# A change to a kernel

A Trainium2 kernel in raw Bass. Each change is traced through the code before it is run; then its result is given, and at the end why.

## The inputs

From the reference program:

~~~python
kernel_name = 'mk_vit_tower_d2_tok_img512_r4_bbe458'
~~~

The reference program's inputs, by name, type and shape:

~~~text
x: float32 [128, 3, 224, 224]
L0_tok_W: float32 [128, 2352]
L0_tok_b: float32 [128]
L0_tok_class_token: float32 [1, 128]
L0_tok_pos_embed: float32 [65, 128]
L0_attn_Wqkv: float32 [128, 1536]
L0_attn_bqkv: float32 [1536]
L0_attn_Wout: float32 [512, 128]
L0_attn_bout: float32 [128]
L0_attn_alphas_raw: float32 [3, 8]
L0_ffn_router_w: float32 [64, 128]
L0_ffn_w1: float32 [512, 128]
L0_ffn_b1: float32 [512]
L0_ffn_w2: float32 [128, 512]
L0_ffn_b2: float32 [128]
L1_attn_W_qkv: float32 [128, 2048]
L1_attn_W_out: float32 [1024, 128]
L1_attn_b_out: float32 [128]
L1_ffn_gate_w: float32 [128, 8]
L1_ffn_gate_b: float32 [8]
L1_ffn_w1: float32 [8, 128, 256]
L1_ffn_b1: float32 [8, 256]
L1_ffn_w2: float32 [8, 256, 128]
L1_ffn_b2: float32 [8, 128]
~~~

## The kernel

This version passes the check below. Parts that the changes do not touch are left out, as marked.

~~~python
import concourse.bass as bass
from concourse import mybir
from contextlib import ExitStack
FP32 = mybir.dt.float32
U32 = mybir.dt.uint32
BF16 = mybir.dt.bfloat16
ALU = mybir.AluOpType
ACT = mybir.ActivationFunctionType
AX = mybir.AxisListType
P = 128
D = 128
GRID = 8
PATCHES = GRID * GRID
SEQ = PATCHES + 1
# ... lines 15 to 18 left out
H, DH = 8, 64
INNER = H * DH
CH = INNER // P
SCALE = DH ** -0.5
# ... lines 23 to 45 left out
def patch_embed(nc, images, x_main, x_tail, h, xn, ps, w_src, w_tok, b_tok, pos, cls, own_loads, later_loads, consts):
# ... lines 47 to 49 left out
    half = P // 2
# ... lines 51 to 54 left out
    RT = 5
    COPIES = 11
    lo, hi = slice(0, half), slice(half, P)
    ctx, sb, sem = stage_scope(nc)
    with ctx:
        xb = sb("x_chunk", [P, RING, 4, n])
        xe = sb("x_ends", [P, 2, n])
        xd = sb("x_ends_gap", [half, 2, n])
        sums = sb("w_sums", [P, 5, HK, half])
        five_seven, three_seven, six, one, two_four, five = (
            sb(f"part_{c}", [P, n]) for c in ("57", "37", "6", "1", "24", "5"))
# ... lines 66 to 91 left out
        def _(sp):
            def load_w(i):
                ks = slice(i * TRI, (i + 1) * TRI)
                sp.dma_start(w_tok[:, ks, :], w_src[:, ks, :]).then_inc(w_in[i], 16)
            for m in range(pairs * HK):
# ... lines 97 to 105 left out
                if k == TRI - 1:
                    if p == 0:
                        for r in range(2):
                            sp.dma_start(w_tok[r * half:(r + 1) * half, KT, :],
                                         w_src[0:half, KT, :]).then_inc(w_end_in, 16)
                        sp.wait_ge(ends_clear, 2)
                    since(sp, ends_used, p - 1)
                    for dst, c in ((xe[0:KR, p % 2, :], 0), (xe[half:half + KR, p % 2, :], 1), (xd[0:KR, p % 2, :], 1)):
# ... lines 114 to 116 left out
        def _(pe):
            def eight_products(p):
# ... lines 119 to 136 left out
                for c in range(2):
                    rows = slice(c * half, (c + 1) * half)
# ... lines 139 to 141 left out
            def seven_products(p, k):
# ... lines 143 to 150 left out
                first, second, fourth = (tr[:, m % RT, i] for i in range(3))
# ... lines 152 to 159 left out
                for i, side in sides:
                    product(2, side, sums[:, i, k, :], (first, second)[i])
# ... lines 162 to 237 left out
        def _(dve):
            hv = h[:, :].rearrange("p (b t) -> p b t", t=SEQ)
            def weight_sums(j):
                k1, k2 = slice(j * TRI, (j + 1) * TRI), slice(HK + j * TRI, HK + (j + 1) * TRI)
# ... lines 242 to 330 left out
class Router:
    T = 5
    def __init__(self, tokens, w, src, logit, prob, top):
        self.w, self.src, self.logit, self.prob, self.top = w, src, logit, prob, top
        self.rows = self.T * P
# ... lines 336 to 339 left out
    def at(self, g, size, lag=3):
        return [k for k in range(self.groups) if self.normed_groups(k, size) + lag - 1 == g]
# ... lines 342 to 345 left out
class Fold:
    def __init__(self, ident, w_v, scale, w_out, w_cls, left, right, wide, finish):
        self.ident, self.w_v, self.scale, self.w_out, self.w_cls = ident, w_v, scale, w_out, w_cls
        self.left, self.right, self.wide, self.finish = left, right, wide, finish
def layer_norm(nc, tag, tokens, h, xn, ps, center_w, mean_w, spread_w, loads=(), fold=None, stale=(), router=None):
# ... lines 351 to 353 left out
    half = 2 * n
# ... lines 355 to 358 left out
    with ctx:
# ... lines 360 to 396 left out
        def _(pe):
            def center(g):
                for q in (2 * g, 2 * g + 1):
                    since(pe, copied, q + 1 - banks)
                    nc.tensor.matmul(ps[:, q % banks, 0:half], center_w[:, :], h[:, q * half:(q + 1) * half],
# ... lines 402 to 409 left out
            def spread(g):
                pe.wait_ge(rstd_done, g + 1)
                since(pe, normed, g)
                for i in range(Q):
                    rows = slice(i * QP, (i + 1) * QP)
# ... lines 415 to 427 left out
            def fold_values():
                pe.wait_ge(wvt_sb, 1)
                for c in range(CH):
                    last = nc.tensor.matmul(ps[:, 0, 0:D], wv_t[:, c, :], fold.w_out[:, c, :],
                                            start=(c == 0), stop=(c == CH - 1))
                last.then_inc(wcls_ps, 1)
            def logits(k):
# ... lines 435 to 438 left out
                for t in range(router.T):
                    first = k * router.rows + t * P
                    last = nc.tensor.matmul(router.logits_ps(ps, k)[:, t, :], xn[:, first:first + P], router.w,
# ... lines 442 to 488 left out
        def _(dve):
            nc.vector.memset(eps[:, :], EPS).then_inc(eps_set, 1)
            def copy(g):
                since(dve, squared, g - SX + 1)
                since(dve, normed, g - SX + 1)
                for q in (2 * g, 2 * g + 1):
                    dve.wait_ge(center_ps, q + 1)
                    nc.vector.tensor_copy(xc[:, g % SX, 2 * (q % 2):2 * (q % 2) + 2, :],
                                          ps[:, q % banks, 0:half].rearrange("p (i n) -> p i n", n=n)).then_inc(copied, 1)
# ... lines 498 to 530 left out
class Routing:
    BATCH = 4
# ... lines 533 to 540 left out
        self.before, self.all_ones = before, all_ones
        self.table, self.pad_i, self.part_i = table, pad_i, part_i
        self.spare = spare
        self.tiles = tokens // P
# ... lines 545 to 548 left out
class Pace:
# ... lines 550 to 553 left out
    def has(self, lag):
        return not self.fixed or 0 <= self.s - lag < self.pairs
# ... lines 556 to 573 left out
def attention(nc, tag, images, h, xn, ps, ident, w_qkv, w_out, w_out_sw, b_out, b_q, b_k, w_cls, alphas,
# ... lines 575 to 580 left out
    QUAD = 4 * SEQ
# ... lines 582 to 584 left out
    with ctx:
        xs = sb(f"xn_pair_{tag}", [P, 4, 2 * PATCHES])
        qk = sb(f"qk_{tag}", [P, 2, 2 * CH, QUAD])
        cq = sb(f"cls_queries_{tag}", [P, 2, CH * (4 * QH + 2)])
        dv = sb(f"dv_{tag}", [P, 4, 2, CH, DH])
# ... lines 590 to 594 left out
        pt = sb(f"probT_{tag}", [P, 4, CH, 2, SEQ])
        res_t = sb(f"resT_{tag}", [P, 2, CH, 2, 2, SEQ])
        u_cls = sb(f"cls_out_{tag}", [P, images])
        if masked:
            v_raw = sb(f"v_raw_{tag}", [P, 2, 2, CH, DH])
            va = [sb(f"v_alpha{n}_{tag}", [P, 2 + 2 * n, 2, CH, DH]) for n in range(2)]
            dc = [sb(f"horner{n}_{tag}", [P, 2, 2, CH, DH]) for n in range(2)]
            dsum = sb(f"cls_values_{tag}", [P, 2, 2, CH, DH])
# ... lines 603 to 613 left out
        if route:
            TM, PAIRS, NAME, W_LO, W_HI = route.most, route.PAIRS, route.NAME, route.W_LO, route.W_HI
            LAST = route.batches - 1
# ... lines 617 to 672 left out
            cols = sb("block_columns_m", [P, 3])
# ... lines 674 to 685 left out
        if masked:
# ... lines 687 to 689 left out
            c_done = [s(f"c{n}_done") for n in range(2)]
# ... lines 691 to 712 left out
        QK_BANK, R_BANK, T_BANK, V_BANK, C_BANK = (((6, 4, 5, 7), (4, 5), 2, 7, 7) if masked else
                                                   ((4, 5, 4, 5), (2, 3), 3, 6, 2))
        O_BANK, O_COL = (6, 0) if masked else (7, D)
# ... lines 716 to 734 left out
        def flat(t):
            return t.rearrange("p i c d -> p (i c d)")
# ... lines 737 to 741 left out
        def batch(t, lag):
            if t.fixed:
                k = t.s // 4 - lag
                return (k, k % 2) if 0 <= k < route.batches else None
            return 2 * t.g + (t.j // 4 - lag), (t.j // 4 - lag) % 2
        def turned_at(i, width=D + E1):
            first = P if i == 4 else (i % 2) * (D + E1)
            return ps[:, 6, first:first + width]
# ... lines 750 to 769 left out
        def _(pool):
            nc.gpsimd.memset(cq[:, :, :], 0.0).then_inc(cq_zero, 1)
            if route:
# ... lines 773 to 775 left out
                for i in range(E1 - 1):
                    first = i * (2 * E1 - 1 - i) // 2
                    nc.gpsimd.iota(pair_codes[:, first:first + E1 - 1 - i], [[1, E1 - 1 - i]], base=i * E1 + i + 1,
# ... lines 779 to 795 left out
            def send(t, first, last):
# ... lines 797 to 801 left out
                own = isinstance(k, int) and k == LAST
                if not own:
                    upto(pool, added, k + 1, LAST)
                pool.sem_inc(pool_waited)
                for i in range(first, last or route.size(k)):
                    if own:
# ... lines 808 to 811 left out
            def by_alpha(n):
                return alphas[:, :, n].unsqueeze(1).unsqueeze(3).to_broadcast([P, 2, CH, DH])
            def add_cls(t):
                quad = t.h - (4 if masked else 3)
                hq = h[:, bass.ds(quad * QUAD, QUAD)].rearrange("p (i t) -> p i t", t=SEQ)
                if masked:
                    sl = (t.j // 2) % 2
                    upto(pool, o_added, quad + 1, quads)
                    nc.gpsimd.tensor_tensor(hq, hq, z[:, sl, :].unsqueeze(2).to_broadcast([P, 4, SEQ]), ALU.add)\
                        .then_inc(h_done, 1)
                else:
                    sl = (t.j // 2) % 2
                    four = slice(None), bass.ds(quad * 4, 4)
                    nc.gpsimd.tensor_tensor(extra[:, sl, 0],
# ... lines 826 to 829 left out
                    nc.gpsimd.tensor_tensor(extra[:, sl, 1], extra[:, sl, 0],
# ... lines 831 to 834 left out
                    nc.gpsimd.tensor_tensor(hq, hq, extra[:, sl, 1], ALU.add).then_inc(h_done, 1)
            def step(t):
                if t.has(1):
# ... lines 838 to 844 left out
                if masked and t.has(5):
                    upto(pool, c_done[0], t.s - 4, pairs)
                    upto(pool, r_ps, t.s - 6, pairs)
                    nc.gpsimd.tensor_tensor(flat(dsum[:, (t.j - 5) % 2]), flat(dv[:, (t.j - 5) % 4]),
                                            flat(dc[0][:, (t.j - 5) % 2]), ALU.add).then_inc(dsum_done, 1)
                if t.even != masked and t.has(depth):
# ... lines 851 to 853 left out
                if masked and t.has(3):
                    upto(pool, v_sb, t.s - 2, pairs)
                    upto(pool, c_done[0], t.s - 4, pairs)
                    nc.gpsimd.tensor_tensor(va[0][:, (t.j - 3) % 2], v_raw[:, (t.j - 3) % 2], by_alpha(1),
                                            ALU.mult).then_inc(va_done, 1)
                if masked and t.has(2):
# ... lines 860 to 864 left out
                if masked and t.has(3):
                    upto(pool, c_done[1], t.s - 6, pairs)
                    nc.gpsimd.tensor_tensor(va[1][:, (t.j - 3) % 4], v_raw[:, (t.j - 3) % 2], by_alpha(0),
                                            ALU.mult).then_inc(va_done, 1)
                if t.has(2):
                    sl = t.j % 2
# ... lines 871 to 878 left out
                    last = nc.gpsimd.tensor_tensor(
                        prob[:, sl, 0:H, :].rearrange("p (c b) k -> p b c k", b=2),
                        kept_of(t)[:, :, 0:CH, 1:SEQ], over_keys(inv[:, :, 0:CH], PATCHES), ALU.mult)
                    if t.even:
                        last = nc.gpsimd.tensor_tensor(prob[:, sl, H, :], kept_of(t)[:, 0, CH, 1:SEQ],
# ... lines 884 to 897 left out
        def _(act):
# ... lines 899 to 912 left out
            def qk_out(t, i):
                if not t.has(0):
# ... lines 915 to 918 left out
                nc.scalar.activation(qk[:, (t.j // 2) % 2, c, :], ps[:, QK_BANK[i], 0:QUAD],
# ... lines 920 to 922 left out
            def product_out(t, i):
                if not t.has(lag_r):
# ... lines 925 to 928 left out
                nc.scalar.activation(
                    res_t[:, k // 2, :, at[0], at[1], :],
                    ps[:, R_BANK[i], 0:CH * SEQ].rearrange("p (c q) -> p c q", q=SEQ), ACT.Copy).then_inc(r_sb, 1)
            def cls_queries(t):
# ... lines 933 to 935 left out
                sl = (t.j // 2) % 2
                for b in range(2):
                    rows = slice(b * DH, (b + 1) * DH)
                    last = nc.scalar.activation(
                        cq[rows, sl, :].rearrange("p (c x) -> p c x", c=CH)[:, :, 0:4 * QH]
                        .rearrange("p c (i q) -> p c i q", q=QH)[:, :, :, b],
                        qk[rows, sl, 0:CH, :].rearrange("p c (i t) -> p c i t", t=SEQ)[:, :, :, 0], ACT.Copy)
                last.then_inc(cq_done, 1)
            def values_out(t):
                if not t.has(2):
                    return
                upto(act, v_ps, t.s - 1, pairs)
                if masked:
                    upto(act, va_done, 2 * t.s - 6, 2 * pairs)
                    nc.scalar.activation(flat(v_raw[:, t.j % 2]), ps[:, V_BANK, :], ACT.Copy).then_inc(v_sb, 1)
                else:
                    nc.scalar.activation(flat(dv[:, (t.j - 2) % 4]), ps[:, V_BANK, :], ACT.Copy)\
                        .then_inc(v_sb, 1)
            def scaled_values_out(t):
                if not masked or not t.has(2):
# ... lines 956 to 962 left out
            def dist_out(t):
                if masked or not t.has(2):
# ... lines 965 to 967 left out
            def cls_probs_out(t):
                if t.even or not t.has(3):
# ... lines 970 to 972 left out
                nc.scalar.activation(
                    pt[:, k:k + 2, :, :, 0].rearrange("p s c i -> p s i c"),
                    ps[:, C_BANK, SUM:SUM + 16].rearrange("p (s i c) -> p s i c", s=2, i=2), ACT.Copy)\
                    .then_inc(tc_sb, 1)
            def copy_turned(t, half):
# ... lines 978 to 980 left out
                upto(act, turned_ps, 2 * k + half + 1, 2 * route.batches)
                upto(act, added, k - 1, route.batches)
                if half:
                    upto(act, rank_ps, k, route.batches)
                nc.scalar.activation(
                    turned[:, par, 2 * half:2 * half + 2, :],
# ... lines 987 to 1040 left out
                    if ends:
                        normalise_rows(t)
                elif t.j % 4 == 1:
                    copy_turned(t, 1)
                    copy_ranks(t)
                    if not ends:
                        normalise_rows(t)
                elif t.j % 4 == 2:
                    copy_weights(t)
                    copy_fifth(t)
                else:
                    copy_biases(t)
            def deviations(t):
                if (at := batch(t, 2)) is None:
                    return
                k, par = at
                n = route.size(k)
                upto(act, moments_done, k + 1, route.batches)
                nc.scalar.activation(log_var[:, 0:n], moments[:, par, 0:n, 1], ACT.Ln, bias=eps[:, 0:1])\
                    .then_inc(log_done, 1)
                upto(act, log_done, k + 1, route.batches)
                upto(act, x_rows, k - 1, route.batches)
                upto(act, shift_done, k - 1, route.batches)
                nc.scalar.activation(rstd[:, par, 0:n], log_var[:, 0:n], ACT.Exp, scale=-0.5).then_inc(rstd_done, 1)
            def exp_gaps(t):
                if (at := batch(t, 3)) is None:
                    return
                k, par = at
                upto(act, gap_done, k + 1, route.batches)
                n = route.size(k)
                nc.scalar.activation(eg[:, 0:n], gap[:, 0:n], ACT.Exp).then_inc(eg_done, 1)
            def exps(t):
                if not t.has(2):
                    return
                upto(act, below_done, t.s - 1, pairs)
                nc.scalar.activation(columns(e_of(t), t.even), columns(e_of(t), t.even), ACT.Exp, scale=-SCALE)\
                    .then_inc(exp_done, 1)
            def step(t):
                if masked:
                    values_out(t)
                    exps(t)
                    product_out(t, 0)
                    product_out(t, 1)
                    cls_probs_out(t)
                    for i in range(4):
                        qk_out(t, i)
                else:
                    product_out(t, 0)
                    product_out(t, 1)
                    values_out(t)
                    qk_out(t, 0)
                    qk_out(t, 1)
                    dist_out(t)
                    exps(t)
                    if route and t.j % 4 == 0:
                        exp_gaps(t)
                    if route and t.j % 4 == 3:
                        deviations(t)
                    cls_probs_out(t)
                    qk_out(t, 2)
                    qk_out(t, 3)
                scaled_values_out(t)
                bank_first = route and t.j % 4 == 2
                if bank_first:
                    empty_bank(t)
                if t.even and t.has(0):
                    cls_queries(t)
                if route and not bank_first:
                    empty_bank(t)
            paced(act, pairs, whole_depth, step, unroll)
            if route:
                act.wait_ge(table_done, 1)
                blocks.scalar(act)
        @block.vector
        def _(dve):
            def order_out(t, n):
                lag = 4 + n
                if not masked or not t.has(lag):
                    return
                upto(dve, p_ps[n], t.s - lag + 1, pairs)
# ... lines 1121 to 1128 stand in the diff
                upto(dve, t_ps, t.s - 2, pairs)
                k = (t.j - 3) % 4
                src = ps[:, T_BANK, :].rearrange("p (c i q) -> p (c i) q", c=CH, i=2)
                out = pt[:, k].rearrange("p c i q -> p (c i) q")
                if masked:
                    upto(dve, tc_sb, t.h - (1 if t.even else 0), quads)
                    nc.vector.tensor_tensor(out[:, :, 1:SEQ], src, out[:, :, 0:1].to_broadcast([P, 2 * CH, PATCHES]),
                                            ALU.subtract).then_inc(t_sb, 1)
                else:
                    nc.vector.tensor_copy(out[:, :, 1:SEQ], src).then_inc(t_sb, 1)
            def add_out(t):
                if t.even == masked or not t.has(depth):
                    return
                quad = t.h - (4 if masked else 3)
                upto(dve, o_ps, quad + 1, quads)
                hq = h[:, bass.ds(quad * QUAD, QUAD)].rearrange("p (n i t) -> p n i t", n=2, i=2)
                oq = ps[:, O_BANK, O_COL:O_COL + QUAD]
                if masked:
                    oq = oq.rearrange("p (i t) -> p i t", t=SEQ)
                    hq = hq.rearrange("p n i t -> p (n i) t")
                    upto(dve, h_done, quad - 1, quads)
                    nc.vector.tensor_tensor(z[:, (t.j // 2) % 2, :], oq[:, :, 0], u_cls[:, bass.ds(quad * 4, 4)], ALU.add)
                    hq, oq = hq[:, :, 1:SEQ], oq[:, :, 1:SEQ]
                else:
                    oq = oq.rearrange("p (i n t) -> p i n t", n=2, i=2)
                    hq = hq.rearrange("p n i t -> p i n t")
                nc.vector.tensor_tensor(hq, oq, hq, ALU.add).then_inc(o_added, 1)
            done, loop = [0], [0]
            def number_of(t, n):
                return n if t.fixed else (t.g - LEAD) * PER_LOOP + n
            def chained(ins):
                done[0] += 1
                ins.then_inc(chain, 1)
                return done[0]
            def after(t, n):
                dve.wait_ge(chain, number_of(t, n))
            def ids(first, n, shape, axes, table):
                t = table[:, first:first + n]
                for a in axes:
                    t = t.unsqueeze(a)
                return t.to_broadcast(shape)
            def measure_rows(t, half):
                if (at := batch(t, 2)) is None:
                    return
                k, par = at
                n = route.size(k)
                if half and n > route.BATCH:
                    dve.wait_ge(turned_sb, 2 * route.batches + 1)
                else:
                    upto(dve, turned_sb, 2 * k + half + 1, 2 * route.batches)
                dve.sem_inc(dve_waited)
                for i in range(2 * half, n if half else 2):
                    last = nc.vector.bn_stats(stats[:, i, :], turned[:, par, i, 0:D])
                last.then_inc(stats_done, 1)
            def find_moments(t):
                if (at := batch(t, 2)) is None:
                    return
                k, par = at
                upto(dve, stats_done, 2 * k + 2, 2 * route.batches)
                upto(dve, x_rows, k - 1, route.batches)
                dve.sem_inc(dve_waited)
                for i in range(route.size(k)):
                    last = nc.vector.bn_aggr(moments[:, par, i, :], stats[:, i, :])
                last.then_inc(moments_done, 1)
            def find_best(t):
                if (at := batch(t, 2)) is None:
                    return
                k, par = at
                n = route.size(k)
                upto(dve, rstd_done, k + 1, route.batches)
                nc.vector.tensor_tensor(logit[:, 0:n], turned[:, par, 0:n, D:D + E1], rstd[:, par, 0:n].unsqueeze(2)
                                        .to_broadcast([P, n, E1]), ALU.mult).then_inc(scaled_done, 1)
                nc.vector.scalar_tensor_tensor(out=shift[:, par, 0:n], in0=moments[:, par, 0:n, 0], scalar=-1.0,
                                               in1=rstd[:, par, 0:n], op0=ALU.mult, op1=ALU.mult)\
                    .then_inc(shift_done, 1)
                upto(dve, scaled_done, k + 1, route.batches)
                c = chained(nc.vector.tensor_tensor(logit[:, 0:n], logit[:, 0:n], route.gate_b.unsqueeze(1)
                                                    .to_broadcast([P, n, E1]), ALU.add))
                after(t, c)
                dve.sem_inc(dve_waited)
# ... lines 1209 to 1267 left out
            def seat(t):
# ... lines 1269 to 1278 left out
                own = chained(nc.vector.tensor_tensor(mine[:, 0:n], place[:, 0:n], chosen[:, par, 0:n], ALU.mult))
                after(t, own)
# ... lines 1281 to 1284 left out
            def find_blocks():
# ... lines 1286 to 1316 left out
                chained(nc.vector.tensor_scalar(cols[:, 0:1], b_base[:, :], float(PAIRS * REGION), None, ALU.min))
                chained(nc.vector.tensor_scalar(b_tri[:, 0:1], b_low[:, :], -0.5, E1 - 1.5, ALU.mult, ALU.add))
                chained(nc.vector.tensor_scalar(cols[:, 1:2], b_low[:, :], float(route.WB), None, ALU.mult))
# ... lines 1320 to 1326 left out
                nc.vector.tensor_scalar(cols[:, 2:3], b_high[:, :], float(route.WB), None, ALU.mult)\
# ... lines 1328 to 1343 left out
            def step(t):
# ... lines 1345 to 1350 left out
                if t.has(2):
# ... lines 1352 to 1374 left out
                if t.has(2) and masked:
# ... lines 1376 to 1386 left out
                if t.has(2):
# ... lines 1388 to 1417 left out
        def _(pe):
# ... lines 1419 to 1430 left out
            def scores(t):
                if not t.has(2):
                    return
                if t.even and not masked:
                    upto(pe, qk_sb, 4 * t.s, 4 * pairs)
                    upto(pe, cq_done, t.h, quads)
                upto(pe, keep_done if masked else below_done, t.s - 2, pairs)
                sl, first = (t.j - 2) // 2 % 2, 0 if t.even else 2
                def cls_scores():
                    for c in range(CH):
                        for i in range(4):
                            last = nc.tensor.matmul(ps[i * QH:(i + 1) * QH, 0, CH * SEQ:(CH + 1) * SEQ],
                                                    cq[:, sl, (c * 4 + i) * QH:(c * 4 + i + 1) * QH],
                                                    qk[:, sl, CH + c, i * SEQ:(i + 1) * SEQ],
                                                    start=(c == 0), stop=(c == CH - 1))
                    return last
                if t.even and not masked:
                    cls_scores()
                for c in range(CH):
                    if t.even and masked:
                        upto(pe, qk_sb, 4 * t.s - 3 + c, 4 * pairs)
                    for i in range(2):
                        for b in range(2):
                            rows = slice(b * DH, (b + 1) * DH)
                            t0 = (first + i) * SEQ
                            last = nc.tensor.matmul(
                                ps[i * PATCHES:(i + 1) * PATCHES, b, c * SEQ:(c + 1) * SEQ],
                                qk[rows, sl, c, t0 + 1:t0 + SEQ], qk[rows, sl, CH + c, t0:t0 + SEQ],
                                start=True, stop=True)
                if t.even and masked:
                    upto(pe, cq_done, t.h, quads)
                    last = cls_scores()
                last.then_inc(s_ps, 1)
            def project_qk(t, i):
                if not t.has(0):
                    return
                if masked:
                    if i == 0:
                        upto(pe, qk_sb, 4 * t.s, 4 * pairs)
                        if not t.even:
                            upto(pe, o_added, t.h - 3, quads)
                    elif i < 3:
                        upto(pe, r_sb, 2 * (t.s - lag_r) + i, images)
                    else:
                        upto(pe, v_sb, t.s - 1, pairs)
                        if not t.even:
                            upto(pe, tc_sb, t.h, quads)
                else:
                    upto(pe, qk_sb, 4 * t.s + i - 1, 4 * pairs)
                c = i + (0 if t.even else CH)
                nc.tensor.matmul(ps[:, QK_BANK[i], 0:QUAD], w_qkv[:, c * P:(c + 1) * P],
                                 xn[:, t.h * QUAD:(t.h + 1) * QUAD], start=True, stop=True).then_inc(qk_ps, 1)
            def last_product(t):
                if not t.has(lag_r):
                    return
                k = (t.j - lag_r) % 4
                upto(pe, v_sb, t.s - 3, pairs)
                upto(pe, t_sb, t.s - 3, pairs)
                upto(pe, tc_sb, t.h - 1, quads)
                if t.edge:
                    upto(pe, r_sb, 2 * (t.s - lag_r), images)
                for c in range(CH):
                    for i in range(2):
                        for b in range(2):
                            rows, half = slice(b * DH, (b + 1) * DH), b ^ i
                            last = nc.tensor.matmul(
                                ps[half * DH:(half + 1) * DH, R_BANK[i], c * SEQ:(c + 1) * SEQ],
                                dv[rows, k, i, c, :], pt[rows, k, c, i, :], start=True, stop=True)
                last.then_inc(r_ps, 1)
            def products(t):
                upto(pe, qk_sb, 4 * t.s, 4 * pairs)
                upto(pe, dv_done, t.s - 2, pairs)
                upto(pe, t_sb, t.s - 3, pairs)
                upto(pe, c_done[0], t.s - 4, pairs)
                upto(pe, c_done[1], t.s - 5, pairs)
                upto(pe, dsum_done, t.s - 5, pairs)
                if t.edge:
                    upto(pe, r_sb, 2 * (t.s - lag_r), images)
                def order(n, i, c):
                    lag = 4 + n
                    k = (t.j - lag) % 4
# ... lines 1512 to 1527 stand in the diff
                        last.then_inc(r_ps, 1)
                for c in range(CH):
# ... lines 1530 to 1542 stand in the diff
                upto(pe, xs_copied, t.s - 1, pairs)
                upto(pe, v_sb, t.s - 2, pairs)
                if masked:
                    upto(pe, qk_sb, 4 * t.s, 4 * pairs)
                    upto(pe, tc_sb, t.h - 1, quads)
                else:
                    if route:
                        bank_empty(t)
                k = (t.j - 2) % 4
                heads = w_qkv[:, 2 * INNER:3 * INNER].rearrange("p (c b d) -> p b c d", c=CH, b=2)
                for i in range(2):
                    for b in range(2):
                        last = nc.tensor.matmul(
                            ps[b * DH:(b + 1) * DH, V_BANK, i * CH * DH:(i + 1) * CH * DH]
                            .rearrange("p (c d) -> p c d", c=CH),
                            xs[:, k, i * PATCHES:(i + 1) * PATCHES], heads[:, b], start=True, stop=True)
                last.then_inc(v_ps, 1)
            def transpose_cls(t):
                if t.even or not t.has(3):
                    return
                upto(pe, norm_done, t.s - 2, pairs)
                if masked:
                    upto(pe, v_sb, t.s - 1, pairs)
                else:
                    upto(pe, r_sb, 2 * (t.s - lag_r) + 1, images)
                pick = ident[:, :].rearrange("p (i x) -> p i x", i=4)[:, :, 0:H]\
                    .rearrange("p i (c b) -> p i c b", b=2)
                for b in range(2):
                    last = nc.tensor.matmul(
                        ps[b * DH:(b + 1) * DH, C_BANK, SUM:SUM + 16].rearrange("p (i c) -> p i c", i=4),
                        prob[:, 0, H, :], pick[:, :, :, b], start=True, stop=True)
                last.then_inc(tc_ps, 1)
            def transpose_probs(t):
                if not t.has(3):
                    return
                upto(pe, norm_done, t.s - 2, pairs)
                if masked:
                    upto(pe, c_done[0], t.s - 3, pairs)
                    if t.edge:
                        upto(pe, t_sb, t.s - 3, pairs)
                else:
                    upto(pe, r_sb, 2 * (t.s - lag_r) + 2, images)
                chunks = prob[:, (t.j - 3) % 2].rearrange("p h k -> p (h k)")
                for c in range(CH):
                    last = nc.tensor.transpose(ps[:, T_BANK, c * P:(c + 1) * P], chunks[:, c * P:(c + 1) * P],
                                               ident[:, :])
                last.then_inc(t_ps, 1)
            def project_dist(t):
                if masked or not t.has(2):
                    return
                upto(pe, w_sb, t.s - 2, pairs)
                if t.even:
                    upto(pe, o_added, t.h - 2, quads)
                nc.tensor.matmul(ps[:, W_BANK, 0:D], xs[:, (t.j - 2) % 4, :], w_dist[:, :], start=True, stop=True)\
                    .then_inc(w_ps, 1)
            def project_out(t):
                if t.even != masked or not t.has(depth - 1):
                    return
                if masked:
                    upto(pe, r_sb, 2 * t.s - 12, images)
                    upto(pe, qk_sb, 4 * t.s + 1, 4 * pairs)
                else:
                    upto(pe, r_sb, 2 * t.s - 6, images)
                    upto(pe, w_sb, t.s - 1, pairs)
                if t.edge:
                    upto(pe, o_added, t.h - (4 if masked else 2), quads)
# ... lines 1609 to 1618 stand in the diff
                                                res_t[:, sl, c, i].rearrange("p n t -> p (n t)"),
                                                start=(c == 0 and i == 0), stop=False)
                if not masked:
                    for n in range(2):
                        last = nc.tensor.matmul(
                            ps[:, O_BANK, O_COL:O_COL + QUAD].rearrange("p (i n t) -> p i n t", i=2, n=2)[:, :, n, :],
                            wv[:, (t.j - 5 + n) % 4, :], dist_pair[:, :, :], start=False, stop=(n == 1))
                last.then_inc(o_ps, 1)
            def bank_empty(t):
                k, j = divmod(t.s - 1, 4)
                if j < 2:
                    upto(pe, turned_sb, 2 * (k - 2) + j + 1, 2 * route.batches)
                if j == 1:
                    upto(pe, ranks_sb, k - 2, route.batches)
                if j == 2:
                    upto(pe, wtt_sb, k - 2, route.batches)
                    if k - 2 == LAST:
                        pe.wait_ge(turned_sb, 2 * route.batches + 1)
                if j == 3:
                    upto(pe, b2_sb, k - 2, route.batches)
            def claim_bank(t):
                upto(pe, v_sb, t.s - 1, pairs)
                bank_empty(t)
            def turn_rows(t, half):
                if (at := batch(t, 2)) is None:
                    return
                k, par = at
                claim_bank(t)
                upto(pe, h_done, 2 * k + half + 1, quads)
                for i in (2 * half, 2 * half + 1):
                    first = (k * route.BATCH + i) * P
                    last = nc.tensor.matmul(turned_at(i), h[:, first:first + P], turn_w[:, :], start=True, stop=True)
                last.then_inc(turned_ps, 1)
            def turn_fifth(t):
                if (at := batch(t, 2)) is None or route.size(at[0]) == route.BATCH:
                    return
                claim_bank(t)
                first = (at[0] * route.BATCH + 4) * P
                nc.tensor.matmul(turned_at(4), h[:, first:first + P], turn_w[:, :], start=True, stop=True)\
                    .then_inc(fifth_ps, 1)
            def rank_rows(t):
                if (at := batch(t, 3)) is None:
                    return
                k, par = at
                n = route.size(k)
                claim_bank(t)
                upto(pe, chosen_done, k + 1, route.batches)
                nc.tensor.matmul(ranks_at(n + 1), route.before, chosen[:, par, 0:n + 1], start=True, stop=False)
                for i in range(n):
                    last = nc.tensor.matmul(ranks_at(n + 1)[:, i + 1:n + 1], route.all_ones,
                                            chosen[:, par, i:i + 1].to_broadcast([P, n - i, PAIRS]),
                                            start=False, stop=(i == n - 1))
                last.then_inc(rank_ps, 1)
            def turn_weights(t):
                if (at := batch(t, 3)) is None:
                    return
                k, par = at
                n = route.size(k)
                claim_bank(t)
                upto(pe, wt_done, k + 1, route.batches)
                nc.tensor.transpose(ps[0:n * E1, 6, 0:P], wt[:, 0:n, :].rearrange("p t e -> p (t e)"),
                                    ident[:, :]).then_inc(wtt_ps, 1)
            def last_rows(t):
                if (at := batch(t, 3)) is None or route.size(at[0]) == route.BATCH:
                    return
                k, par = at
                upto(pe, below_done, pairs, pairs)
                upto(pe, h_done, quads, quads)
                four, n, fifth = biases_at(k, route.size(k))
                for i in range(n + 1):
                    first = (k * route.BATCH + i) * P
                    nc.tensor.matmul(four[:, i, :] if i < n else fifth, h[:, first:first + P], ident[:, :],
                                     start=True, stop=False)
            def weigh_biases(t):
                if (at := batch(t, 3)) is None:
                    return
                k, par = at
                rows = route.size(k) * E1
                claim_bank(t)
                upto(pe, wtt_sb, k + 1, route.batches)
# ... lines 1699 to 1743 left out
            if route:
                pe.wait_ge(cols_done, 1)
                for c in range(3):
                    last = nc.tensor.transpose(ps[0:1, 4, c * P:(c + 1) * P], cols[:, c:c + 1], ident[:, :])
# ... lines 1748 to 1750 left out
def routed_mlp(nc, tokens, h, xn, ps, routed, expert_ids, before, all_ones, ident, w1, b1, w2, b2):
    T = routed.T
# ... lines 1753 to 1759 left out
    with ctx:
# ... lines 1761 to 1765 left out
        first = sb("first_choice", [P, 2, T, E0])
        second = sb("second_choice", [P, 2, T, E0])
        both = sb("both_choices", [P, 2, T + 1, E0], BF16)
# ... lines 1769 to 1797 left out
        def half(t, i):
            return t[:, i * n:(i + 1) * n]
        @block.tensor
        def _(pe):
# ... lines 1802 to 1810 left out
            def spread_gate(g):
                pe.wait_ge(wide_done, g + 1)
                since(pe, bc_done, 2 * g)
                for k, (t0, t1) in enumerate(PARTS):
# ... lines 1815 to 1818 left out
            def up(i, c):
                since(pe, g_done, C * i + c - 1)
                nc.tensor.matmul(ps[:, 4 + c % 2, 0:n], w1[:, c * P:(c + 1) * P], half(xn, i),
# ... lines 1822 to 1843 left out
        def _(act):
# ... lines 1845 to 1850 left out
            def copy_gate(g):
                since(act, y_done, 2 * g - 2)
                for k, (t0, t1) in enumerate(PARTS):
# ... lines 1854 to 1862 left out
        def _(dve):
            nc.vector.memset(carry[:, :], 0.0).then_inc(carry_set, 1)
            nc.vector.memset(both[:, :, T, :], 0.0)
            def choose(g):
                sl = g % 2
                for t in range(T):
                    last = nc.vector.max_index(idx[:, sl, t, :], top[:, g, t, :], logit[:, g, t, :])
                last.then_inc(idx_done, 1)
                dve.wait_ge(idx_done, g + 1)
                nc.vector.tensor_copy(idf[:, sl], idx[:, sl, :, 0:2]).then_inc(idf_done, 1)
                dve.wait_ge(idf_done, g + 1)
                for k, out in enumerate((first, second)):
                    nc.vector.tensor_tensor(out[:, sl], each_tile(expert_ids[:, :]),
                                            each_expert(idf[:, sl, :, k]), ALU.is_equal).then_inc(choice_done, 1)
                dve.wait_ge(choice_done, 2 * g + 2)
                since(dve, rank_ps, g - 1)
                nc.vector.tensor_tensor(both[:, sl, 0:T], first[:, sl], second[:, sl], ALU.add).then_inc(both_done, 1)
            def weigh(g):
                sl = g % 2
                nc.vector.tensor_reduce(total[:, sl], prob[:, g], AX.X, ALU.add).then_inc(total_done, 1)
# ... lines 1883 to 1886 left out
                nc.vector.tensor_tensor(count[:, sl], places[:, 0:T, :], each_tile(carry[:, :]),
# ... lines 1888 to 1890 left out
                nc.vector.scalar_tensor_tensor(out=kept[:, sl], in0=count[:, sl], scalar=float(CAPACITY),
                                               in1=both[:, sl, 0:T], op0=ALU.is_lt, op1=ALU.mult).then_inc(kept_done, 1)
                dve.wait_ge(kept_done, g + 1)
                nc.vector.tensor_tensor(terms[:, sl], kept[:, sl], prob[:, g], ALU.mult).then_inc(terms_done, 1)
                dve.wait_ge(total_done, g + 1)
                nc.vector.reciprocal(inv[:, sl], total[:, sl]).then_inc(inv_done, 1)
                dve.wait_ge(terms_done, g + 1)
                nc.vector.tensor_reduce(gsum[:, sl], terms[:, sl], AX.X, ALU.add).then_inc(sum_done, 1)
                dve.wait_ge(sum_done, g + 1)
                dve.wait_ge(inv_done, g + 1)
                nc.vector.tensor_tensor(gate[:, sl], gsum[:, sl], inv[:, sl], ALU.mult).then_inc(gate_done, 1)
                dve.wait_ge(gate_done, g + 1)
                since(dve, bc_ps, 2 * g - 2)
                nc.vector.tensor_copy(gate_w[:, sl], gate[:, sl].unsqueeze(2).to_broadcast([P, T, P]))\
                    .then_inc(wide_done, 1)
            def gated(i):
# ... lines 1907 to 1910 left out
                nc.vector.scalar_tensor_tensor(out=y[:, i % 2, :], in0=ps[:, 6 + i % 2, 0:n], scalar=b2[:, 0:1],
                                               in1=half(gate_all[:, g % 2, :], i % 2),
# ... lines 1913 to 1925 left out
        def _(pool):
            for i in range(2 * G):
                pool.wait_ge(y_done, i + 1)
                nc.gpsimd.tensor_tensor(half(h, i), half(h, i), y[:, i % 2, :], ALU.add).then_inc(h_done, 1)
class PairBlocks:
    RB, RY, RW = 12, 4, 4
# ... lines 1932 to 1934 left out
    def __init__(self, tokens, w_all, out, rows_at, steps_at):
# ... lines 1936 to 1943 left out
        RB, RY, RW = self.RB, self.RY, self.RW
# ... lines 1945 to 1953 left out
        self.nc, self.ps, self.ident, self.region = nc, ps, ident, region
# ... lines 1955 to 2000 left out
        def load(s, row=None):
# ... lines 2002 to 2029 left out
    def tensor(self, pe):
        nc, ps, blk, hid, xt, RB = self.nc, self.ps, self.blk, self.hid, self.xt, self.RB
# ... lines 2032 to 2037 left out
        def up(s):
# ... lines 2039 to 2044 left out
            for b, (w, signal) in enumerate(zip(weights_of(s), (self.up_lo, self.up_hi))):
# ... lines 2046 to 2049 left out
        def down(s):
# ... lines 2051 to 2053 left out
            for b, w in enumerate(weights_of(s)):
# ... lines 2055 to 2067 left out
        nc, ps, hid, xt, wb, RW, WB = self.nc, self.ps, self.hid, self.xt, self.wb, self.RW, self.WB
# ... lines 2069 to 2096 left out
    def vector(self, dve):
        nc, ps, hid, wb, blk, half_y, ys = self.nc, self.ps, self.hid, self.wb, self.blk, self.half_y, self.ys
        RB, RY, RW, WB, W_LO, W_HI = self.RB, self.RY, self.RW, self.WB, self.W_LO, self.W_HI
# ... lines 2100 to 2116 left out
        def weigh(s):
            sl = s % RB
            dve.wait_ge(self.y_ps, s + 1)
            nc.vector.scalar_tensor_tensor(out=half_y[:, s % 2, :], in0=ps[:, 5 + s % 2, 0:D],
                                           scalar=blk[:, sl, W_LO:W_LO + 1], in1=blk[:, sl, D:2 * D],
# ... lines 2122 to 2124 left out
            nc.vector.scalar_tensor_tensor(out=ys[:, s % RY, :], in0=ps[:, 5 + s % 2, D:2 * D],
                                           scalar=blk[:, sl, W_HI:W_HI + 1], in1=half_y[:, s % 2, :],
                                           op0=ALU.mult, op1=ALU.add).then_inc(self.y_done, 1)
        def step(at):
            first = at(0)
            fetching = first is not None and first < self.full
            if fetching:
                column = column_of(first)
# ... lines 2133 to 2136 left out
            if fetching:
                fetch_weights(first, column)
        self.pipeline(step)
def vit_tower(nc, A, images, out):
# ... lines 2141 to 2143 left out
    with ctx:
        ps = ctx.enter_context(nc.psum_tensor("ps", [P, 8, BANK], FP32))
        S = {}
        def place(names):
            loads = []
            for name in names:
# ... lines 2150 to 2152 left out
                loads.append((S[name][tuple(slice(None) for _ in shape)], ap))
# ... lines 2154 to 2171 left out
        def swapped(name):
            ap, shape = A[name]
            S[name + "_sw"] = ctx.enter_context(nc.sbuf_tensor(f"s_{name}_sw", shape, FP32))
            return [(S[name + "_sw"][0:DH, :, :], ap[DH:P]), (S[name + "_sw"][DH:P, :, :], ap[0:DH])]
        first_loads += swapped("a0_wout")
        with ExitStack() as patch_scope:
            own_loads = []
            for name in ("w_tok", "b_tok", "pos", "cls"):
                ap, shape = A[name]
                S[name] = patch_scope.enter_context(nc.sbuf_tensor(f"s_{name}", shape, FP32))
                if name != "w_tok":
                    own_loads.append((S[name][tuple(slice(None) for _ in shape)], ap))
# ... lines 2184 to 2227 left out
def kernel(x, L0_tok_W, L0_tok_b, L0_tok_class_token, L0_tok_pos_embed, L0_attn_Wqkv, L0_attn_bqkv,
# ... lines 2229 to 2243 left out
    rows = patch_rows(x)
# ... lines 2245 to 2253 left out
    wout1 = a(L1_attn_W_out).reshape(H, 2, DH, D)
# ... lines 2255 to 2258 left out
    data = {
# ... lines 2260 to 2268 left out
        "a0_alpha_col": np.repeat(a(L0_attn_alphas_raw).T, DH, axis=0).reshape(CH, P, ORDER)
# ... lines 2270 to 2306 left out
~~~

## The check

Each version is built for the chip and then run in the instruction-level simulator with its race detector on. The run must end, and the outputs must be finite and agree with the reference within bounds. A version can fail by a data race, a semaphore race, a deadlock, NaN or inf, wrong values, a read of memory that it has not written, or a refusal by the build. The simulator fills memory that was never written with NaN and refuses most reads of bytes that still belong to an earlier tile. The race detector takes semaphore waits and drains, with what follows from them, as order. Queue order serves between TensorE's matmuls and transposes, except in the row-tile case below; on another engine it does not order a compute instruction's write after an earlier compute instruction's read, whatever the distance. It also counts as data races, when nothing orders them, two engines on one PSUM bank and 32-partition quadrant, reads included; two matmuls from different row tiles of one tiling mode into one bank and quadrant; and two Pool instructions in which different Q7 cores both read or both write the same 16 partitions, the cores being counted from each operand's start partition. A wait on an engine's compute instruction covers its earlier compute instructions. Most reads of SBUF or PSUM bytes last written under another tensor's name are refused, padding included.

## Change 1, to the kernel above

~~~diff
--- before.py
+++ after.py
@@ -1121,8 +1121,14 @@
                 upto(dve, va_done, 2 * (t.s - lag) + 1 + n, 2 * pairs)
                 if n == 0:
                     upto(dve, dsum_done, t.s - 5, pairs)
-                nc.vector.tensor_tensor(flat(dc[n][:, (t.j - lag) % 2]), ps[:, 2 + n, :],
-                                        flat(va[n][:, (t.j - lag) % (2 + 2 * n)]), ALU.add).then_inc(c_done[n], 1)
+                out, add = flat(dc[n][:, (t.j - lag) % 2]), flat(va[n][:, (t.j - lag) % (2 + 2 * n)])
+                if n == 0:
+                    nc.vector.tensor_tensor(out, ps[:, 2, :], add, ALU.add).then_inc(c_done[0], 1)
+                else:
+                    for b in range(2):
+                        rows, other = slice(b * DH, (b + 1) * DH), slice((1 - b) * DH, (2 - b) * DH)
+                        last = nc.vector.tensor_tensor(out[rows], ps[other, 3, :], add[rows], ALU.add)
+                    last.then_inc(c_done[1], 1)
             def probs_out(t):
                 if not t.has(3):
                     return
@@ -1512,16 +1518,17 @@
                     values = dv[:, k] if n == 0 else dc[0][:, (t.j - lag) % 2]
                     col = (i * CH + c) * DH
                     for b in range(2):
-                        rows = slice(b * DH, (b + 1) * DH)
-                        last = nc.tensor.matmul(ps[rows, 2 + n, col:col + DH], pt[rows, k, c, i, 1:SEQ],
+                        rows, half = slice(b * DH, (b + 1) * DH), b ^ n
+                        last = nc.tensor.matmul(ps[half * DH:(half + 1) * DH, 2 + n, col:col + DH],
+                                                pt[rows, k, c, i, 1:SEQ],
                                                 values[rows, i, c, :], start=True, stop=True)
                     if i == 1 and c == CH - 1:
                         last.then_inc(p_ps[n], 1)
                 def crossed(values, i, c, cols, first):
                     k = (t.j - 6) % 4
                     for b in range(2):
-                        rows, other = slice(b * DH, (b + 1) * DH), slice((1 - b) * DH, (2 - b) * DH)
-                        last = nc.tensor.matmul(ps[other, R_BANK[i], c * SEQ:c * SEQ + cols],
+                        rows, half = slice(b * DH, (b + 1) * DH), b ^ (1 - i)
+                        last = nc.tensor.matmul(ps[half * DH:(half + 1) * DH, R_BANK[i], c * SEQ:c * SEQ + cols],
                                                 values[rows, (t.j - 6) % 2, i, c, :], pt[rows, k, c, i, 0:cols],
                                                 start=first, stop=not first)
                     if i == 1 and c == CH - 1 and not first:
@@ -1530,13 +1537,12 @@
                     for i in range(2):
                         if t.has(4):
                             order(0, i, c)
-                        if t.has(6):
-                            crossed(dc[1], i, c, SEQ, True)
-                    for i in range(2):
                         if t.has(5):
                             order(1, i, c)
-                        if t.has(6):
-                            crossed(dsum, i, c, 1, False)
+                    for values, cols, first in ((dc[1], SEQ, True), (dsum, 1, False)):
+                        for i in range(2):
+                            if t.has(6):
+                                crossed(values, i, c, cols, first)
             def project_v(t):
                 if not t.has(2):
                     return
@@ -1609,10 +1615,11 @@
                 sl = (t.j // 2) % 2
                 half = QUAD // 2
                 if masked:
-                    for c in range(CH):
-                        last = nc.tensor.matmul(ps[:, O_BANK, O_COL:O_COL + QUAD], w_out_sw[:, c, :],
-                                                res_t[:, sl, c].rearrange("p n i t -> p (n i t)"),
-                                                start=(c == 0), stop=(c == CH - 1))
+                    by_image = ps[:, O_BANK, O_COL:O_COL + QUAD].rearrange("p (n i t) -> p n i t", n=2, i=2)
+                    for i, w in enumerate((w_out_sw, w_out)):
+                        for c in range(CH):
+                            last = nc.tensor.matmul(by_image[:, :, i, :], w[:, c, :], res_t[:, sl, c, :, i, :],
+                                                    start=(c == 0 and i == 0), stop=(c == CH - 1 and i == 1))
                 for i, w in enumerate((w_out, w_out_sw) if not masked else ()):
                     for c in range(CH):
                         last = nc.tensor.matmul(ps[:, O_BANK, O_COL + i * half:O_COL + (i + 1) * half], w[:, c, :],
~~~

### Trace

1. Hunks in order.
 - `order_out`: n=0 unchanged in effect (bank 2). n=1 becomes two 64-partition adds reading `ps[other, 3, :]`, with `add[rows]`, into `out[rows]`. `c_done[1]` rises on the second.
 - `order`: output half becomes `b ^ n`, so bank 3 (n=1) receives head b in the other half.
 - `crossed`: output half becomes `b ^ (1 - i)`. Bank 4 (i=0) stays crossed and bank 5 (i=1) becomes straight.
 - Loop over c: both `order` calls run per image, then `dc[1]` for both images, then `dsum` for both.
 - `project_out`, masked: eight matmuls instead of four, strided by image, `w_out_sw` for i=0 and `w_out` for i=1. Bank 6, columns 0:260.

2. Does head b reach its right rows in `dc[1]`? For n=1, b=0 the contraction rows are 0..63 and the output is partitions 64..127 of bank 3. `order_out` with b=0 reads `ps[64:128, 3, :]`, adds `add[0:64]` and writes `out[0:64]`. For b=1 the three are 0..63, 64..127 and 64..127. `dc[1]` therefore keeps its old layout, and columns `(i * CH + c) * DH` run 0 to 448 plus 64 = 512, the same order as `flat`.

3. Is the shifted add a legal operand set? Input 0 is in PSUM at partition 64 or 0, input 1 in SBUF at 0 or 64. There is one PSUM input and one SBUF tensor input. The Trainium skill's page on VectorE performance modes bases its refusal and its hang on two SBUF inputs starting in different quadrants, and treats input and output start quadrants as separate. Only one SBUF input exists, so neither applies. The output is in SBUF, and all starts are 0 or 64.

4. Does `c_done[1]` still count right? One increment per step, on the second add. A wait on it covers the first add as well. At t.s = 10 PE waits `c_done[1]` up to 5, that is pairs 0..4. `order(1)` then writes pair 5 into bank 3, after the read of pair 4, and `crossed` reads `dc[1]` of pair 4. Pool's `va[1]` rewrite waits `c_done[1], t.s - 6` before reusing its slot, and that too covers both halves.

5. Do two row tiles meet in one bank and quadrant? Row tile b goes to half b in bank 2, half 1-b in bank 3, half 1-b in bank 4 and half b in bank 5. Within each bank, every half gets one row tile only, and `dsum` follows the same map as `dc[1]`. Projections into banks 4 and 5, and transposes into bank 2, use all 128 rows, not a 64-row mode. In the unmasked layer, `last_product` writes bank 2 straight and bank 3 crossed, which matches the new map too.

6. Does the reordering of the loop break a dependence? All waits of `products` stand before the loop, so moving `order(1)` ahead of `crossed(dc[1])` passes no wait.
 - `p_ps[1]` now fires before the last `crossed` matmuls of the same step. DVE then writes `dc[1][(t.j - 5) % 2]`, while those matmuls read `dc[1][(t.j - 6) % 2]`, the other slot. The slot being written was last read in step s-1, before this signal; the skill's TensorE page has matmuls completing in program order.
 - `p_ps[0]` still follows the last `order(0)`. The n=0 add writes slot `(t.j - 4) % 2` of `dc[0]`, whereas `order(1)` reads slot `(t.j - 5) % 2`.
 - `dsum` is rewritten after `upto(pool, r_ps, t.s - 6, pairs)`, and `r_ps` still rises on the last `dsum` matmul (i=1, c=3).
 - While DVE reads bank 3, the later matmuls of the step's `products` go to banks 4 and 5.

7. Does the accumulation in banks 4 and 5 survive? For c=0, `dc[1]` with start=True writes columns 0:65 of bank 4, then of bank 5. `dsum` then adds to column 0 in each. For c=1 the start clears the bits of the half it writes, but c=0 is complete and its data stay. Since dc[1] and dsum of one (i, c, b) use the same half, column 0 of each chunk gets both terms. At c=3 the columns are 195:260.

8. Does `project_out` pair weights and rows properly? `product_out` copies all partitions of bank 4 to image 0 and bank 5 to image 1 of the pair. Image 0 has heads swapped and takes `w_out_sw`; image 1 is straight and takes `w_out`. The old masked reading `"p n i t -> p (n i t)"` fixes n as pair and i as image, so `res_t[:, sl, c, :, i, :]` is [128, 2, 65], equal to `by_image[:, :, i, :]`. `add_out` reads `oq` in order (n i t), and `z` takes token 0 in the same order.

9. Are the flags right in bank 6? The first matmul (i=0, c=0) has start and clears the whole 2 KiB bank's bits on all quadrants, then sets those of its own columns: 0:65 and 130:195. For i=1, c=0 there is no start, and columns 65:130 and 195:260 have clear bits, so it overwrites; c=1..3 add. The PSUM page describes exactly this for disjoint columns. `project_qk(0)` also uses bank 6, but no matmul enters between the eight, and `upto(pe, qk_sb, 4 * t.s + 1, 4 * pairs)` plus the `o_added` waits stand as before.

10. Is `w_out` written before it is read in the masked layer? It is a parameter of `attention`, and `Fold` takes a `w_out` that `fold_values` reads by chunk. The masked call, the placing of `a0_wout` and its load wait are in left-out lines, so this is not decided by print; nothing shown contradicts it. Its chunk shape [:, c, :] is that of `w_out_sw`.

11. Weighing: the head map is consistent from `order(1)` through `order_out`, and from `crossed` through `project_out`. The semaphore counts are unchanged and no wait moves. The riskiest new access is `w_out` in the masked layer, followed by the shifted PSUM read, which `ps[other, 3, :]` paired with `half = b ^ n` closes. The forecast is a pass.

Verdict before the run: it passes the check (chance of passing: 83 in 100).

### Result

The version passed the check. It also gave the right result on a Trainium2 chip.

## Why change 1 passed

A near version failed with a data race:

~~~text
PsumBankConflict: PSUM bank conflict (core 0): PE WRITE(ps) and the earlier PE WRITE(ps) both use PSUM bank 3, partitions 64-95, and nothing orders them: the earlier instruction is PE instruction #755 and engine PE is only synchronized with PE instructions through #729. PSUM collision: two Tensor Engine matmuls from different row tiles (stationary operands at SBUF partitions 64 and 0, tiling mode 64x64) write the same PSUM bank quadrant (partitions 64-127 and 64-127) without ordering. The PE array runs different row tiles of one tiling mode concurrently; on trn2 this is NRT error 1004 (PSUM_COLLISION) at 4 or more fp32 columns per matmul and silently wrong sums at 1-2 columns.
[cut]
~~~

From that version to this one (the hunks that bear on the fault; 3 others are left out):

~~~diff
--- before.py
+++ after.py
@@ -1122,14 +1122,11 @@
                 if n == 0:
                     upto(dve, dsum_done, t.s - 5, pairs)
-                out, add = dc[n][:, (t.j - lag) % 2], va[n][:, (t.j - lag) % (2 + 2 * n)]
+                out, add = flat(dc[n][:, (t.j - lag) % 2]), flat(va[n][:, (t.j - lag) % (2 + 2 * n)])
                 if n == 0:
-                    nc.vector.tensor_tensor(flat(out), ps[:, 2, :], flat(add), ALU.add).then_inc(c_done[0], 1)
+                    nc.vector.tensor_tensor(out, ps[:, 2, :], add, ALU.add).then_inc(c_done[0], 1)
                 else:
-                    own = CH * DH
-                    nc.vector.tensor_tensor(flat(out)[:, 0:own], ps[:, 3, 0:own], flat(add)[:, 0:own], ALU.add)
                     for b in range(2):
                         rows, other = slice(b * DH, (b + 1) * DH), slice((1 - b) * DH, (2 - b) * DH)
-                        last = nc.vector.tensor_tensor(flat(out)[rows, own:], ps[other, 3, own:],
-                                                       flat(add)[rows, own:], ALU.add)
+                        last = nc.vector.tensor_tensor(out[rows], ps[other, 3, :], add[rows], ALU.add)
                     last.then_inc(c_done[1], 1)
             def probs_out(t):
@@ -1522,5 +1519,5 @@
                     col = (i * CH + c) * DH
                     for b in range(2):
-                        rows, half = slice(b * DH, (b + 1) * DH), b ^ (n & i)
+                        rows, half = slice(b * DH, (b + 1) * DH), b ^ n
                         last = nc.tensor.matmul(ps[half * DH:(half + 1) * DH, 2 + n, col:col + DH],
                                                 pt[rows, k, c, i, 1:SEQ],
~~~

The place most easily broken is bank 3, which takes the second-order products of both images and all four chunks. Row tile b there may write only one half of the partitions. `rows, half = slice(b * DH, (b + 1) * DH), b ^ n` keeps that: with n = 1, b = 0 always writes partitions 64-127 and b = 1 always 0-63, whatever i and c are.

The near version had `b ^ (n & i)`. For i = 0 the map was straight, so row tile 64 wrote partitions 64-127. For i = 1 it was crossed, so row tile 0 wrote the same half. The message names that: bank 3, stationary operands at partitions 64 and 0, both on 64-127, unordered. The likely pair is i = 0, b = 1 and i = 1, b = 0. Their columns are disjoint, but the bank and quadrant are shared.

The rule stands in the message and in the Trainium skill's page on PSUM: different row tiles may not write one bank and quadrant at once, so queue order does not serve.

The reader had to follow. `last = nc.vector.tensor_tensor(out[rows], ps[other, 3, :], add[rows], ALU.add)` takes all 512 columns from the crossed half, so `dc[1]` keeps its layout. The near version crossed only the columns from `own` on, matching its mixed map.

The trace in hindsight. The forecast was right. Step 5 decided it: it gave each half of banks 2 to 5 a single row tile, the property the near version lost in bank 3. Step 2 closed the matching read. 

Recounted: `upto(pe, c_done[1], t.s - 5, pairs)` at t.s = 10 asks for 5, pairs 0 to 4; image 0 in bank 6 takes columns 0:65 and 130:195, image 1 takes 65:130 and 195:260.

Step 10 left open whether `w_out` is loaded in the masked layer, and step 8's placing of banks 4 and 5 in `res_t` uses `at`, set in left-out lines. The simulator's pass settles both for its run, and the separate right result on a chip agrees.

To carry over. When matmuls of different 64-row tiles of one tiling mode share a PSUM bank, list the row tile that writes each half over every loop index, and check that no index lets a second row tile into a half without a wait or an explicit drain. Then check that the reader takes each half by the same map.
